# A change to a kernel

A Trainium2 kernel in raw Bass. Each change is traced through the code before it is run; then its result is given, and at the end why.

## The inputs

The reference program's inputs, by name, type and shape:

~~~text
x: float32 [32, 100, 256]
ctx_1024: float32 [32, 361, 256]
L0_xattn_Wq: float32 [256, 256]
L0_xattn_bq: float32 [256]
L0_xattn_Wkv: float32 [256, 512]
L0_xattn_bkv: float32 [512]
L0_ffn_centroids: float32 [8, 256]
L0_ffn_ln_g: float32 [8, 256]
L0_ffn_ln_b: float32 [8, 256]
L0_ffn_w1: float32 [8, 1024, 256]
L0_ffn_b1: float32 [8, 1024]
L0_ffn_w2: float32 [8, 256, 1024]
L0_ffn_b2: float32 [8, 256]
L1_xattn_Wq: float32 [256, 256]
L1_xattn_bq: float32 [256]
L1_xattn_Wk: float32 [256, 256]
L1_xattn_bk: float32 [256]
L1_xattn_Wv: float32 [256, 256]
L1_xattn_bv: float32 [256]
L1_xattn_Wo: float32 [256, 256]
L1_xattn_bo: float32 [256]
L1_xattn_g0: float32 [256]
L1_xattn_b0: float32 [256]
L1_xattn_g1: float32 [256]
L1_xattn_b1: float32 [256]
L1_ffn_Wg: float32 [8, 256]
L1_ffn_W1: float32 [8, 1024, 256]
L1_ffn_b1: float32 [8, 1024]
L1_ffn_Wo: float32 [256, 512]
L1_ffn_bo: float32 [256]
~~~

## The kernel

This version passes the check below. Parts that the changes do not touch are left out, as marked.

~~~python
from contextlib import ExitStack
import concourse.bass as bass
from concourse import mybir
ALU = mybir.AluOpType
ACT = mybir.ActivationFunctionType
F32 = mybir.dt.float32
BF16 = mybir.dt.bfloat16
F32R = mybir.dt.float32r
I32 = mybir.dt.int32
AX_X = mybir.AxisListType.X
NB, LQ, LK, D = 32, 100, 361, 256
DC = D // 128
LKP = LK + LK % 2
KTILES = [(0, 121), (121, 120), (241, 120)]
E = 8
F = 1024
FC = F // 128
GH = F // 2
TOK = NB * LQ
FLAT = TOK // 128
# ... lines 21 to 24 left out
NT1 = slot_tiles(2 * TOK)
NTMAX = 64
EARLY, LISTED = 4, 1
KEPT = {"before": [LQ, LQ], "ones": [128, 128], "run": [128, E, NB], "pref": [LQ, E], "tile_no": [128, NTMAX],
# ... lines 29 to 31 left out
        self.r, self.p, self.low = r, p, low
# ... lines 33 to 55 left out
def stage_semaphore(nc, sems, name):
    sems.append(nc.alloc_semaphore(name=name))
# ... lines 58 to 63 left out
        self.engine, self.sem, self.base, self.n = engine, sem, 0, 0
# ... lines 65 to 72 left out
def attention(nc, layer, t, env):
# ... lines 74 to 76 left out
    PER = DC * HT
# ... lines 78 to 80 left out
    NP = H // 2
# ... lines 82 to 89 left out
    def place(pos):
        r, t = pos // PER, pos % PER
        return slice(ROWS * r, ROWS * r + ROWS), t // HT, t % HT
    def head_at(pos):
        rows, chunk, m = place(pos)
# ... lines 95 to 97 left out
    with ExitStack() as ctx:
        def sb(name, shape, dt=F32):
            return ctx.enter_context(nc.sbuf_tensor(tag + name, shape, dt))
        def sem(name):
            return stage_semaphore(nc, sems, tag + name)
# ... lines 103 to 106 left out
        ident = sb("ident", [128, 128])
# ... lines 108 to 149 left out
        keep = sb("keep", [LQ, D])
        rows = sb("rows", [128, DC, E])
        if layer == 1:
# ... lines 153 to 159 left out
            gidx = [sb(f"gidx{p}", [LQ, 1], I32) for p in range(2)]
# ... lines 161 to 223 left out
        dve_turns = sem("dve_turns")
        pool_turns = env["pool_turns"]
# ... lines 226 to 234 left out
        gidx_ready = sem("gidx_ready")
        first = [(bq, t["bq"]), (bk, t["bk"]), (ident, t["ident"]), (wq, t["wq"])]
# ... lines 237 to 249 left out
        def _(sp):
# ... lines 251 to 257 left out
            def store(b):
                sp.wait_ge(keep_ready, b.count(1, 1))
                sp.dma_start(t["keep"][bass.ds(b.at * LQ, LQ), :], keep[:]).then_inc(keep_stored, 16)
                if layer == 1:
                    sp.wait_ge(x3_ready, b.count(1, 1))
                    sp.dma_start(t["x_rows"][bass.ds(b.at * LQ, LQ), :],
                                 X[0:LQ, bass.ds(b.at, 1), :].rearrange("q o d -> q (o d)")).then_inc(x_stored, 16)
# ... lines 265 to 299 left out
        def _(pe):
# ... lines 301 to 354 left out
            def score_rows(b, j):
# ... lines 356 to 361 left out
                for half in range(2):
                    rows, chunk, m = place(half * NP + j)
# ... lines 364 to 372 left out
            def scores(b, s):
# ... lines 374 to 382 left out
                for r in range(GROUPS):
                    rows = place(PER * r)[0]
                    nc.tensor.matmul(ST[0:n, r, 0:PER * LQ], ones_bf[rows, 0:n], MXM[rows, :, :, :],
                                     start=True, stop=False)
                for k, (K, Q) in enumerate(((KT[b.p], QM[b.p]), (KT[b.p], QL), (KL[b.p], QM[b.p]))):
                    for t in range(0, PER, HT):
                        for r in range(GROUPS):
                            rows, chunk, _ = place(PER * r + t)
# ... lines 391 to 439 left out
            def step(b, fr, ahead, back, tail):
                nxt, nxt2, prev = b.plus(1), b.plus(2), b.plus(-1)
                def rows_of(*pairs):
# ... lines 443 to 643 left out
        def _(pool):
# ... lines 645 to 694 left out
                nc.gpsimd.tensor_copy(gidx[b.p][:], env["slots"][:, bass.ds(b.at, 1)]).then_inc(gidx_ready, 1)
            def gather(b):
                pool.wait_ge(gidx_ready, b.count(1, 1))
                wait_apart()
                nc.gpsimd.indirect_dma_start(yg[b.p][:], None, t["ys"], bass.IndirectOffsetOnAxis(gidx[b.p][:], 0)
                                             ).then_inc(yg_loaded[b.p], 16)
# ... lines 701 to 735 left out
            def residual1(b):
                row = X[0:LQ, bass.ds(b.at, 1), :].rearrange("q o d -> q (o d)")
                pool.wait_ge(o3_ready, b.count(1, 1))
                nc.gpsimd.tensor_tensor(row, row, o3[:], ALU.add).then_inc(x3_ready, 1)
# ... lines 740 to 808 left out
        def _(dve):
            V_ = nc.vector
            link = Links(dve, dve_own[0])
            def wait_apart():
                dve.sem_inc(dve_turns, 1)
# ... lines 814 to 819 left out
            def variance(k, b):
# ... lines 821 to 825 left out
                V_.tensor_scalar(ve[k][:], mv[k][:, 1:2], LN_EPS, None, ALU.add).then_inc(var_ready[k], 1)
# ... lines 827 to 830 left out
            def input_stats(b):
                if layer == 1:
                    dve.wait_ge(yg_loaded[b.p], b.r * 16 + 16)
                    V_.scalar_tensor_tensor(xrow(b), yg[b.p][:], env["alpha"][:, bass.ds(b.at, 1)], xrow(b),
                                            ALU.mult, ALU.add).then_inc(x2_done, 1)
                    dve.wait_ge(x2_done, b.count(1, 1))
                norm_stats(0, b, xrow(b))
            def masked_queries(b):
                if b.low >= 2:
                    dve.wait_ge(st_ps, b.count(NS, -NS))
                for h in range(DC):
                    dve.wait_ge(qf_ready, b.count(DC, h + 1))
                    V_.tensor_tensor(
                        QM[b.p][:, h], qf[:, h, :].unsqueeze(1).to_broadcast([128, HT, LQ]),
                        mask[:].unsqueeze(2).to_broadcast([128, HT, LQ]), ALU.mult).then_inc(qm_ready, 1)
# ... lines 846 to 860 left out
            def normalise(b):
# ... lines 862 to 866 left out
                V_.tensor_tensor(o[:].rearrange("q (h d) -> q h d", h=H), mm[:, :, 0:HD],
                                 rs[:].unsqueeze(2).to_broadcast([LQ, H, HD]), ALU.mult).then_inc(norm_read, 1)
# ... lines 869 to 881 left out
            def shifted(out, k, shift):
                return V_.scalar_tensor_tensor(out, out, rstd[k][:], shift, ALU.mult, ALU.add)
# ... lines 884 to 887 left out
            def tail1c(b):
                rstd_of(1, b)
                shifted(o1[:], 1, b0b[:]).then_inc(o1_ready, 1)
# ... lines 891 to 906 left out
            def end1(b, part):
                if part == 0:
                    rstd_of(2, b)
                    shifted(o3[:], 2, b1b[:]).then_inc(o3_ready, 1)
# ... lines 911 to 985 left out
        link.sem, link.base, link.n = own[1], (i - LOOP_FROM // 2) * per, 0
# ... lines 987 to 989 left out
    link.sem, link.base, link.n = own[2], 0, 0
# ... lines 991 to 993 left out
def routing(nc, layer, t, env):
    NT = (NT0, NT1)[layer]
# ... lines 996 to 998 left out
    with ExitStack() as ctx:
        def sb(name, shape, dt=F32):
            return ctx.enter_context(nc.sbuf_tensor(tag + name, shape, dt))
        def sem(name):
            return stage_semaphore(nc, sems, tag + name)
        before, ones, run, pref, tile_no, tok_no, ident = (env["kept"][n] for n in KEPT)
# ... lines 1005 to 1018 left out
        val = [sb(f"val{k}", [LQ, NB]) for k in range(2)]
        den = sb("den", [LQ, NB])
# ... lines 1021 to 1024 left out
        seqs = sb("seqs", [LQ, 2, NB], BF16)
        in_row = [sb("in_row0", [LQ, 128, NB], BF16)]
        in_tile = [sb("in_tile0", [LQ, 3, NT, NB], BF16)]
        if layer == 0:
            rows_of = sb("rows_of", [LQ, 128, NB], BF16)
            tiles_of = sb("tiles_of", [LQ, NT, NB], BF16)
        else:
            spare = env["high"][0:LQ, EARLY:E].rearrange("q e c f -> q (e c f)").bitcast(BF16)
            ends = [0, 128 * NB, 128 * NB + NT * NB, 2 * 128 * NB + NT * NB, 2 * 128 * NB + 4 * NT * NB]
            rows_of, tiles_of, row1, tile1 = (spare[:, a:z] for a, z in zip(ends, ends[1:]))
            rows_of, row1 = (v.rearrange("q (r b) -> q r b", b=NB) for v in (rows_of, row1))
            tiles_of = tiles_of.rearrange("q (j b) -> q j b", b=NB)
            in_row.append(row1)
            in_tile.append(tile1.rearrange("q (a j b) -> q a j b", a=3, b=NB))
        tok_f = sb("tok_f", [128, NT])
# ... lines 1040 to 1047 stand in the diff
        flat_ps = sem("flat_ps")
        by_seq_ready = sem("by_seq_ready")
        by_seq_stored = sem("by_seq_stored")
# ... lines 1051 to 1053 left out
        act_done = sem("act_done")
        mask_ready = sem("mask_ready")
        counted = sem("counted")
# ... lines 1057 to 1063 stand in the diff
        def _(sp):
            for dst, src in consts:
                sp.dma_start(dst[:], src).then_inc(loaded, 16)
# ... lines 1067 to 1070 left out
            if layer == 1:
                sp.wait_ge(by_seq_ready, 1)
                sp.dma_start(t["lists"].rearrange("k b q -> b k q"), by_seq[:]).then_inc(by_seq_stored, 16)
                sp.wait_ge(by_seq_stored, 16)
                sp.dma_start(env["flat"][:], t["lists"].rearrange("k b q -> k (b q)").rearrange(
                    "k (p i) -> p k i", i=FLAT)).then_inc(flat_loaded, 16)
                sp.wait_ge(flat_loaded, 16)
        @block.scalar
        def _(act):
            act.wait_ge(act_ready, 1)
            if layer == 0:
                nc.scalar.activation(env["alpha"][:], top[:], ACT.Sigmoid).then_inc(act_done, 1)
            else:
                nc.scalar.activation(pr[:], w[:], ACT.Exp).then_inc(act_done, 1)
# ... lines 1085 to 1091 stand in the diff
            pe.wait_ge(mask_ready, 1)
            nc.tensor.matmul(PS[0:LQ, 0, 0:BE], before[:], MM[:].rearrange("q b e -> q (b e)"),
                             start=True, stop=True)
            nc.tensor.matmul(PS[:, 1, 0:BE], ones[0:LQ, :], MM[:].rearrange("q b e -> q (b e)"),
                             start=True, stop=True).then_inc(counted, 1)
# ... lines 1097 to 1104 stand in the diff
                for b in range(NB):
                    if b == NB // 2:
                        pe.wait_ge(slots_ready, 2 * k + 2)
                    last = nc.tensor.matmul(PS[:, 2, 0:2 * NT], in_row[k][:, :, b],
# ... lines 1109 to 1112 left out
        def _(dve):
# ... lines 1114 to 1124 left out
                link(V_.tensor_copy(env["tile_e"][:], fl[:]))
# ... lines 1126 to 1135 left out
            else:
# ... lines 1137 to 1146 left out
                link(V_.tensor_copy(val[1][:], top[:]))
                link(V_.tensor_tensor(MM[:], M[0][:], M[1][:], ALU.add))
                V_.tensor_tensor(den[:], val[0][:], val[1][:], ALU.add).then_inc(mask_ready, 1)
                dve.wait_ge(mask_ready, 1)
# ... lines 1151 to 1157 stand in the diff
            link(V_.tensor_tensor_scan(upto[:].rearrange("p e b -> p (e b)"), run[:].rearrange("p e b -> p (e b)"),
                                       tot[:].rearrange("p e b -> p (e b)"), 0.0, ALU.mult, ALU.add))
            link(V_.tensor_scalar(count[:], upto[:, :, NB - 1], 127.0, None, ALU.add))
# ... lines 1161 to 1165 left out
            link(V_.tensor_tensor(pos[:], PS[0:LQ, 0, 0:BE].rearrange("q (b e) -> q b e", e=E),
                                  upto[0:LQ].rearrange("q e b -> q b e"), ALU.add))
            link(V_.tensor_tensor(pos[:], pos[:], over_b(tbase, LQ), ALU.add))
            for k in range(layer + 1):
# ... lines 1170 to 1178 stand in the diff
                link(V_.tensor_copy(row_b[:], row_i[:]))
                if k == 0:
                    dve.wait_ge(loaded, 16 * len(consts))
                for half in range(2):
# ... lines 1183 to 1194 left out
            if layer == 1:
                for e in range(LISTED):
                    dve.wait_ge(high_ready, e + 1)
                    V_.tensor_tensor(env["low"][:, e], env["w1"][:, e], env["high"][:, e], ALU.subtract
                                     ).then_inc(env["split"], 1)
                dve.wait_ge(high_ready, EARLY)
# ... lines 1201 to 1211 stand in the diff
def expert_tiles(nc, t, env):
    NT = NT0
# ... lines 1214 to 1217 left out
    with ExitStack() as ctx:
        def sb(name, shape, dt=F32):
            return ctx.enter_context(nc.sbuf_tensor(tag + name, shape, dt))
        def sem(name):
            return stage_semaphore(nc, sems, tag + name)
        w2 = env["w1"][:].rearrange("p e c f -> p e (c f)")
        ident = env["kept"]["ident"]
        lng, lnb, b1, b2 = (dst for dst, _ in env["small"])
        small_loaded, SMALL = env["small_loaded"], 16 * len(env["small"])
        xs = [sb(f"xs{p}", [128, D]) for p in range(2)]
# ... lines 1228 to 1240 left out
        PY = ctx.enter_context(nc.psum_tensor(tag + "PY", [128, 2, 512], F32))
        rows_loaded = [sem(f"rows_loaded{p}") for p in range(2)]
        x_ps = sem("x_ps")
        xT_ready = sem("xT_ready")
        h_ps = sem("h_ps")
# ... lines 1246 to 1253 left out
        y_ready = sem("y_ready")
# ... lines 1255 to 1257 left out
            return engine.value_load(env["tile_e"][0:1, bass.ds(j, 1)], min_val=0, max_val=E - 1)
        @block.sync
        def _(sp):
            def up_weights(j, p, first):
                e = expert_of(sp, j)
                if not first:
                    sp.wait_ge(h_ps, j * 2 - 2)
                sp.dma_start(wS[p][:].rearrange("p c f -> p (c f)"),
                             t["w1"][:, bass.ds(e, 1)].rearrange("p o c f -> p (o c f)")).then_inc(w_staged[p], 16)
            def store(j, p):
                sp.wait_ge(y_ready, j + 1)
                sp.dma_start(t["ys"][bass.ds(j * 128, 128), :], y[p][:]).then_inc(y_stored[p], 16)
# ... lines 1270 to 1283 left out
        def _(pool):
            def gather(j):
                if j >= 2:
                    pool.wait_ge(x_ps, j - 1)
                nc.gpsimd.indirect_dma_start(xs[j % 2][:], None, t["keep"],
                                             bass.IndirectOffsetOnAxis(env["toks"][:, j:j + 1], 0)
                                             ).then_inc(rows_loaded[j % 2], 16)
# ... lines 1291 to 1304 left out
        def _(pe):
            def rows(j, p, r, first):
                pe.wait_ge(rows_loaded[p], r * 16 + 16)
# ... lines 1308 to 1312 left out
            def up(j, p, r, far):
# ... lines 1314 to 1318 left out
                for g in range(G):
# ... lines 1320 to 1323 left out
                    if g % 4 == 3:
                        last.then_inc(h_ps, 1)
            def down(j, p, far):
                pe.wait_ge(h_low_pool, j + 1)
                pe.wait_ge(w2_low_ready, j + 1)
                if far >= 2:
                    pe.wait_ge(y_ready, j - 1)
                steps = [(g, h, w) for g in range(G) for h, w in ((hT_high, w2_high), (hT_high, w2_low), (hT_low, w2_high))]
                for k, (g, h, w) in enumerate(steps):
                    last = nc.tensor.matmul(PY[:, p, 0:D], h[p][:, g, :], w[p][:, g, :],
                                            start=(k == 0), stop=(k == len(steps) - 1))
                last.then_inc(y_ps, 1)
# ... lines 1336 to 1353 left out
        def _(act):
            def hidden(j, p, far):
                e = expert_of(act, j)
                act.wait_ge(h_ps, j * 2 + 1)
# ... lines 1358 to 1363 left out
            def hidden_high(j, p):
                act.wait_ge(hT_act, j + 1)
                act.wait_ge(hT_dve, j + 1)
                nc.scalar.activation(hT_high[p][:].rearrange("p g q -> p (g q)"),
                                     hT[p][:].rearrange("p g q -> p (g q)"), ACT.Copy).then_inc(h_high, 1)
# ... lines 1369 to 1393 left out
        def _(dve):
            V_ = nc.vector
            def columns(j, first):
                e = expert_of(dve, j)
                dve.wait_ge(x_ps, j + 1)
                if not first:
                    dve.wait_ge(h_ps, j * 2)
                for c in range(DC):
                    a = V_.tensor_scalar(xT[:, c, :], PX[:, c * 128:(c + 1) * 128],
                                         lng[:, bass.ds(e * DC + c, 1)], lnb[:, bass.ds(e * DC + c, 1)],
                                         ALU.mult, ALU.add)
                a.then_inc(xT_ready, 1)
            def hidden(j, p, far):
                e = expert_of(dve, j)
                dve.wait_ge(h_ps, j * 2 + 2)
# ... lines 1409 to 1420 left out
            def finish(j, p, r, low):
# ... lines 1422 to 1426 left out
                V_.tensor_tensor(y[p][:], PY[:, p, 0:D], row, ALU.add).then_inc(y_ready, 1)
# ... lines 1428 to 1451 left out
    end_stage(nc, sems)
def gated_tiles(nc, t, env):
# ... lines 1454 to 1460 stand in the diff
    with ExitStack() as ctx:
        def sb(name, shape, dt=F32):
            return ctx.enter_context(nc.sbuf_tensor(tag + name, shape, dt))
        def sem(name):
            return stage_semaphore(nc, sems, tag + name)
        w1, high, low, b1, ident = env["w1"], env["high"], env["low"], env["second_buf"], env["kept"]["ident"]
# ... lines 1467 to 1482 stand in the diff
        PX = ctx.enter_context(nc.psum_tensor(tag + "PX", [128, 512], F32))
        PH = ctx.enter_context(nc.psum_tensor(tag + "PH", [128, 2, 2, 512], F32))
# ... lines 1485 to 1492 stand in the diff
        xT_ready = sem("xT_ready")
        high_ready = sem("high_ready")
        xr_loaded = [sem(f"xr_loaded{p}") for p in range(DEEP)]
        xr_ready = sem("xr_ready")
        h_ps = sem("h_ps")
        sig_in = sem("sig_in")
# ... lines 1499 to 1508 stand in the diff
        gT_sb = sem("gT_sb")
# ... lines 1510 to 1516 stand in the diff
        def expert_of(engine, j):
# ... lines 1518 to 1547 stand in the diff
            for p in range(DEEP):
# ... lines 1549 to 1582 stand in the diff
                pe.wait_ge(rows_loaded[p], r * 16 + 16)
                if not first:
# ... lines 1585 to 1588 left out
            def up(j, e, p, far):
# ... lines 1590 to 1598 left out
                last.then_inc(h_ps, 1)
# ... lines 1600 to 1606 left out
            with pe.Fori(1, (NT - 1) // DEEP) as i:
                for p in range(DEEP):
                    e = expert_of(pe, i * DEEP + p)
                    rows(i * DEEP + (p + 1), (p + 1) % DEEP, i + (p + 1) // DEEP, False)
                    up(i * DEEP + p, e, p % 2, 2)
            for j in range((NT - 1) // DEEP * DEEP, NT):
                e = expert_of(pe, j)
# ... lines 1614 to 1643 stand in the diff
                act.wait_ge(sig_in, j + 1)
                if not first:
                    act.wait_ge(h_ready, j)
                nc.scalar.activation(sg[:], ab[:, GH:F], ACT.Sigmoid).then_inc(sig_done, 1)
            def high_columns(j, p, first):
                act.wait_ge(x_ps, j + 1)
                if not first:
                    act.wait_ge(h_ps, j - 1)
                nc.scalar.activation(xTh[p][:].rearrange("p c q -> p (c q)"), PX[:, 0:D], ACT.Copy).then_inc(xT_high, 1)
            for e in range(EARLY, E):
                nc.scalar.activation(high[:, e], w1[:, e], ACT.Copy).then_inc(high_ready, 1)
# ... lines 1655 to 1664 left out
                    sigmoid(i * 2 + p, False)
            for j in range((NT - 2) // 2 * 2, NT):
# ... lines 1667 to 1695 stand in the diff
            def columns(j, p, first):
                dve.wait_ge(xT_high, j + 1)
                if not first:
                    dve.wait_ge(h_ps, j - 1)
                V_.tensor_tensor(xTl[p][:].rearrange("p c q -> p (c q)"), PX[:, 0:D],
                                 xTh[p][:].rearrange("p c q -> p (c q)"), ALU.subtract).then_inc(xT_ready, 1)
            def split(e):
                if e >= EARLY:
                    dve.wait_ge(high_ready, e + 1 - EARLY)
                V_.tensor_tensor(low[:, e], w1[:, e], high[:, e], ALU.subtract).then_inc(env["split"], 1)
            def biased(j, p, first):
                e = expert_of(dve, j)
                bias = b1[:, bass.ds(e, 1), :].rearrange("p o f -> p (o f)")
                dve.wait_ge(h_ps, j + 1)
                if not first:
                    dve.wait_ge(h_ready, j)
                V_.tensor_tensor(ab[:, GH:F], PH[:, p, 1, :], bias[:, GH:F], ALU.add).then_inc(sig_in, 1)
                V_.tensor_tensor(ab[:, 0:GH], PH[:, p, 0, :], bias[:, 0:GH], ALU.add).then_inc(h_read, 1)
            def gated(j, p, r, first):
                dve.wait_ge(h_read, j + 1)
                dve.wait_ge(sig_done, j + 1)
# ... lines 1717 to 1734 stand in the diff
            dve.wait_ge(ssum_ready, 1)
            columns(0, 0, True)
            columns(1, 1, True)
# ... lines 1738 to 1784 stand in the diff
            return ctx.enter_context(nc.sbuf_tensor(name, shape, dt))
        X = sb("X", [128, NB, D])
# ... lines 1787 to 1802 stand in the diff
            io = {"x": t["x"], "ctx": t["ctx"], "keep": t["keep"], "x_rows": t["x_rows"], "ys": t.get("ys"),
                  "w1": t["E1_w1"] if layer else t["E0_w2"].rearrange("p e (c g) d -> p e c (g d)", c=DC)}
            env["slots"] = slots[0]
            attention(nc, layer, {**consts, **io, **mine}, env)
            env["slots"] = slots
            mine = {n[3:]: a for n, a in t.items() if n.startswith(f"E{layer}_")}
            with ExitStack() as inner:
                if layer == 0:
                    second = None
                    env["second"] = []
                    places = [inner.enter_context(nc.sbuf_tensor(f"e0_{n}", shape, F32)) for n, shape in (
                        ("lng", [128, E * DC]), ("lnb", [128, E * DC]), ("b1", [128, E * FC]), ("b2", [128, E, D]))]
                    sources = (mine["lng"], mine["lnb"], mine["b1"], mine["b2"].partition_broadcast(128))
                    env["small"] = [(p[:], s) for p, s in zip(places, sources)]
                    env["small_loaded"] = inner.enter_context(nc.semaphore("small_loaded0"))
                else:
# ... lines 1819 to 1824 stand in the diff
                env["second_buf"] = second
                env["second_loaded"] = inner.enter_context(nc.semaphore(f"second_loaded{layer}"))
                shared = {n: t[n] for n in ("keep", "gated", "out_rows", "x_rows", "lists")}
                routing(nc, layer, {**consts, **shared}, env)
# ... lines 1829 to 1833 left out
def constants():
# ... lines 1835 to 1837 left out
    rows = np.ones((128, 1), np.float32)
    half = mybir.dt.np(BF16)
    each = np.ones((LQ, 1, NB), half)
    return {
# ... lines 1842 to 1844 left out
        "run": np.tile((np.arange(NB) > 0).astype(np.float32), (128, E, 1)),
        "pref": rows[0:LQ] * (E - np.arange(E, dtype=np.float32)),
        "tile_no": rows * np.arange(NTMAX, dtype=np.float32),
# ... lines 1848 to 1853 stand in the diff
def layouts(a):
    import numpy as np
    def chunks(w):
        return w.reshape(-1, 128, w.shape[-1]).transpose(1, 0, 2)
    def columns(v):
        return v.reshape(-1, 128).T
# ... lines 1860 to 1895 left out
~~~

## The check

Each version is built for the chip and then run in the instruction-level simulator with its race detector on. The run must end, and the outputs must be finite and agree with the reference within bounds. A version can fail by a data race, a semaphore race, a deadlock, NaN or inf, wrong values, a read of memory that it has not written, or a refusal by the build. The simulator fills memory that was never written with NaN and refuses most reads of bytes that still belong to an earlier tile.

## Change 1, to the kernel above

~~~diff
--- before.py
+++ after.py
@@ -1040,8 +1040,10 @@
         seq_f = sb("seq_f", [128, NT])
         if layer == 1:
             second = sb("second_choice", [128, NT])
-            by_token = sb("by_token", [LQ, 4, NB])
-            by_seq = sb("by_seq", [NB, 4, LQ])
+            by_token = sb("by_token", [LQ, 2, NB])
+            by_seq = sb("by_seq", [NB, 2, LQ])
+            seq_1 = sb("seq_1", [128, NT])
+            tok_1 = sb("tok_1", [128, NT])
         PS = ctx.enter_context(nc.psum_tensor(tag + "PS", [128, 4, 512], F32))
         loaded = sem("loaded")
         flat_ready = sem("flat_ready")
@@ -1057,7 +1059,7 @@
         slots_ready = sem("slots_ready")
         listed = sem("listed")
         high_ready = sem("high_ready")
-        consts = [(rows_of, t["rows_of"]), (tiles_of, t["tiles_of"][:, 0:NT]), (seqs, t["seqs"])]
+        consts = [(rows_of, t["rows_of"]), (tiles_of, t["tiles_of"][:, 0:NT]), (seqs, t["seqs_up" if layer else "seqs"])]
         block = ctx.enter_context(nc.Block())
         AFF = env["aff"]
         @block.sync
@@ -1085,7 +1087,7 @@
                 for e in range(EARLY):
                     nc.scalar.activation(env["high"][:, e], env["w1"][:, e], ACT.Copy).then_inc(high_ready, 1)
                 act.wait_ge(flat_ps, 1)
-                nc.scalar.activation(by_seq[:].rearrange("b k q -> b (k q)"), PS[0:NB, 3, 0:4 * LQ], ACT.Copy
+                nc.scalar.activation(by_seq[:].rearrange("b k q -> b (k q)"), PS[0:NB, 3, 0:2 * LQ], ACT.Copy
                                      ).then_inc(by_seq_ready, 1)
         @block.tensor
         def _(pe):
@@ -1097,8 +1099,8 @@
             for k in range(layer + 1):
                 pe.wait_ge(slots_ready, 2 * k + 1)
                 if k == 1:
-                    pe.wait_ge(flat_ready, 4)
-                    for a in range(4):
+                    pe.wait_ge(flat_ready, 2)
+                    for a in range(2):
                         last = nc.tensor.transpose(PS[0:NB, 3, a * LQ:(a + 1) * LQ], by_token[:, a, :],
                                                    ident[0:LQ, 0:LQ])
                     last.then_inc(flat_ps, 1)
@@ -1151,7 +1153,7 @@
                 link(V_.tensor_scalar(den[:], den[:], 1e-9, None, ALU.add))
                 link(V_.reciprocal(den[:], den[:]))
                 for k in range(2):
-                    V_.tensor_tensor(by_token[:, 2 + k, :], val[k][:], den[:], ALU.mult).then_inc(flat_ready, 1)
+                    V_.tensor_tensor(by_token[:, k, :], val[k][:], den[:], ALU.mult).then_inc(flat_ready, 1)
                 dve.wait_ge(flat_ready, 2)
             dve.wait_ge(counted, 1)
             link(V_.tensor_copy(tot[:].rearrange("p e b -> p b e"), PS[:, 1, 0:BE].rearrange("p (b e) -> p b e", e=E)))
@@ -1170,9 +1172,6 @@
                 link(V_.tensor_tensor(w[:], pos[:], M[k][:], ALU.mult))
                 link(V_.tensor_reduce(den[:], w[:], AX_X, ALU.add))
                 link(V_.tensor_copy(env["slots"][k][:], den[:]))
-                if layer == 1:
-                    V_.tensor_copy(by_token[:, k, :], den[:]).then_inc(flat_ready, 1)
-                    dve.wait_ge(flat_ready, 3 + k)
                 link(V_.tensor_scalar(tile_i[:], env["slots"][k][:], 7, None, ALU.logical_shift_right))
                 link(V_.tensor_scalar(row_i[:], env["slots"][k][:], 127, None, ALU.bitwise_and))
                 link(V_.tensor_copy(tile_b[:], tile_i[:]))
@@ -1201,11 +1200,18 @@
             dve.wait_ge(listed, 1)
             link(V_.tensor_copy(seq_f[:], PS[:, 2, 0:NT]))
             if layer == 1:
-                link(V_.tensor_scalar(second[:], seq_f[:], float(NB), None, ALU.is_ge))
-                link(V_.scalar_tensor_tensor(seq_f[:], second[:], float(-NB), seq_f[:], ALU.mult, ALU.add))
-            link(V_.tensor_copy(tok_f[:], PS[:, 2, NT:2 * NT]))
-            link(V_.scalar_tensor_tensor(tok_f[:], seq_f[:], float(LQ), tok_f[:], ALU.mult, ALU.add))
-            link(V_.tensor_copy(env["toks"][:, 0:NT], tok_f[:]))
+                link(V_.tensor_scalar(second[:], seq_f[:], float(NB + 1), None, ALU.is_ge))
+                link(V_.scalar_tensor_tensor(seq_1[:], second[:], float(-NB), seq_f[:], ALU.mult, ALU.add))
+                link(V_.tensor_copy(tok_1[:], PS[:, 2, NT:2 * NT]))
+                link(V_.scalar_tensor_tensor(tok_f[:], seq_1[:], float(LQ), tok_1[:], ALU.mult, ALU.add))
+                link(V_.tensor_scalar(tok_f[:], tok_f[:], float(-LQ), 0.0, ALU.add, ALU.max))
+                link(V_.tensor_copy(env["toks"][:, 0:NT], tok_f[:]))
+                link(V_.scalar_tensor_tensor(tok_f[:], seq_f[:], float(LQ), tok_1[:], ALU.mult, ALU.add))
+                link(V_.tensor_copy(env["places"][:, 0:NT], tok_f[:]))
+            else:
+                link(V_.tensor_copy(tok_f[:], PS[:, 2, NT:2 * NT]))
+                link(V_.scalar_tensor_tensor(tok_f[:], seq_f[:], float(LQ), tok_f[:], ALU.mult, ALU.add))
+                link(V_.tensor_copy(env["toks"][:, 0:NT], tok_f[:]))
             if layer == 0:
                 dve.wait_ge(act_done, 1)
     end_stage(nc, sems)
@@ -1454,7 +1460,7 @@
     NT = NT1
     G = GH // 128
     DEEP = 4
-    RING = 4
+    BLOCKS = (0, 1, 2, 4, 8, 16, FLAT)
     FIRST = 3
     tag = "g1_"
     sems = []
@@ -1467,16 +1473,20 @@
         wo = sb("wo", [128, G, D])
         b2 = sb("b2", [128, D])
         ssum = sb("ssum", [128, FLAT])
-        where = sb("where", [128, 2, FLAT], I32)
-        gidx = [sb(f"gidx{p}", [128, 1], I32) for p in range(DEEP)]
         xs = [sb(f"xs{p}", [128, D]) for p in range(DEEP)]
         xTh = [sb(f"xTh{p}", [128, DC, 128], F32R) for p in range(2)]
         xTl = [sb(f"xTl{p}", [128, DC, 128], F32R) for p in range(2)]
         ab = sb("ab", [128, F])
         sg = sb("sg", [128, GH])
-        hs = [sb(f"hs{p}", [128, GH]) for p in range(2)]
-        GR = [w1[:, p, 0, :].rearrange("q (k f) -> q k f", k=2) for p in range(RING)]
-        comb = [sb(f"comb{p}", [128, GH]) for p in range(2)]
+        hs = [sb(f"hs{p}", [128, GH]) for p in range(DEEP)]
+        early = w1[:].rearrange("q (k e) c f -> q k (e c f)", k=2).rearrange("q k (i f) -> q k i f", f=GH)
+        late = nc.alloc_sbuf_tensor_at(tag + "late", [128, 2, FLAT - 16, GH], F32, offset=env["high_at"])
+        def rows_at(k, b, n=1):
+            return early[:, k, b:b + n, :] if b < 16 else late[:, k, b - 16:b - 16 + n, :]
+        def row_at(k, b):
+            return rows_at(k, b).rearrange("q o f -> q (o f)")
+        def block_of(b):
+            return max(i for i in range(len(BLOCKS) - 1) if BLOCKS[i] <= b)
         xr = [sb(f"xr{p}", [128, D]) for p in range(DEEP)]
         gT = [sb(f"gT{p}", [128, G, 128]) for p in range(2)]
         y = [sb(f"y{p}", [128, D]) for p in range(DEEP)]
@@ -1485,8 +1495,6 @@
         PT = ctx.enter_context(nc.psum_tensor(tag + "PT", [128, 512], F32))
         PY = ctx.enter_context(nc.psum_tensor(tag + "PY", [128, 2, 512], F32))
         small_loaded = sem("small_loaded")
-        turns = env["pool_turns"]
-        gidx_ready = sem("gidx_ready")
         rows_loaded = [sem(f"rows_loaded{p}") for p in range(DEEP)]
         x_ps = sem("x_ps")
         xT_high = sem("xT_high")
@@ -1499,10 +1507,9 @@
         h_read = sem("h_read")
         sig_done = sem("sig_done")
         h_ready = sem("h_ready")
-        g_stored = [sem(f"g_stored{p}") for p in range(2)]
+        g_stored = [sem(f"g_stored{p}") for p in range(DEEP)]
         ssum_ready = sem("ssum_ready")
-        where_ready = sem("where_ready")
-        g_loaded = [sem(f"g_loaded{p}") for p in range(RING)]
+        g_loaded = [sem(f"g_loaded{i}") for i in range(len(BLOCKS) - 1)]
         part_ready = sem("part_ready")
         comb_ready = sem("comb_ready")
         gT_ps = sem("gT_ps")
@@ -1510,7 +1517,6 @@
         y_ps = sem("y_ps")
         y_ready = sem("y_ready")
         y_stored = [sem(f"y_stored{p}") for p in range(DEEP)]
-        dve_turns = sem("dve_turns")
         small = [(wo, t["wo"]), (b2, t["b2"].partition_broadcast(128))]
         SMALL = 16 * len(small)
         block = ctx.enter_context(nc.Block())
@@ -1518,30 +1524,26 @@
             return engine.value_load(env["tile_e"][0:1, bass.ds(j, 1)], min_val=0, max_val=E - 1)
         @block.sync
         def _(sp):
-            def store(j, p):
-                sp.wait_ge(h_ready, j + 1)
-                sp.dma_start(t["gated"][bass.ds(j * 128, 128), :], hs[p][:]).then_inc(g_stored[p], 16)
             def load_x(b, p):
-                sp.dma_start(xr[p][:], t["x_rows"].rearrange("(p i) d -> p i d", i=FLAT)[:, bass.ds(b, 1), :].rearrange(
+                sp.dma_start(xr[p][:], t["x_rows"].rearrange("(p i) d -> p i d", i=FLAT)[:, b:b + 1, :].rearrange(
                     "p o d -> p (o d)")).then_inc(xr_loaded[p], 16)
             for dst, src in small:
                 sp.dma_start(dst[:], src).then_inc(small_loaded, 16)
             for p in range(DEEP):
                 load_x(p, p)
-            with sp.Fori(0, NT // 2) as i:
-                for p in range(2):
-                    store(i * 2 + p, p)
-            for j in range(NT // 2 * 2, NT):
-                store(j, j % 2)
+            for p in range(DEEP):
+                sp.wait_ge(g_stored[p], 16 * len(range(p, NT, DEEP)))
+            sp.wait_ge(sig_done, NT)
+            sp.wait_ge(h_ps, NT)
+            for i, (b, end) in enumerate(zip(BLOCKS, BLOCKS[1:])):
+                for k in range(2):
+                    rows = t["gated"][LQ + k * TOK:LQ + (k + 1) * TOK].rearrange("(p i) f -> p i f", i=FLAT)
+                    sp.dma_start(rows_at(k, b, end - b), rows[:, b:end]).then_inc(g_loaded[i], 16)
             def store_out(b, p):
                 sp.wait_ge(y_ready, b + 1)
-                sp.dma_start(t["out_rows"].rearrange("(p i) d -> p i d", i=FLAT)[:, bass.ds(b, 1), :].rearrange(
+                sp.dma_start(t["out_rows"].rearrange("(p i) d -> p i d", i=FLAT)[:, b:b + 1, :].rearrange(
                     "p o d -> p (o d)"), y[p][:]).then_inc(y_stored[p], 16)
-            with sp.Fori(0, FLAT // DEEP - 1) as i:
-                for p in range(DEEP):
-                    store_out(i * DEEP + p, p)
-                    load_x(i * DEEP + (p + DEEP), p)
-            for b in range((FLAT // DEEP - 1) * DEEP, FLAT):
+            for b in range(FLAT):
                 store_out(b, b % DEEP)
                 if b + DEEP < FLAT:
                     load_x(b + DEEP, b % DEEP)
@@ -1549,34 +1551,22 @@
                 sp.wait_ge(y_stored[p], 16 * len(range(p, FLAT, DEEP)))
         @block.gpsimd
         def _(pool):
-            def gather(j, p, first):
-                if not first:
+            def gather(j):
+                if j >= DEEP:
                     pool.wait_ge(x_ps, j - (DEEP - 1))
-                pool.sem_inc(turns, 1)
-                nc.gpsimd.tensor_copy(gidx[p][:], env["toks"][:, bass.ds(j, 1)]).then_inc(gidx_ready, 1)
-                pool.wait_ge(gidx_ready, j + 1)
-                pool.sem_inc(turns, 1)
-                nc.gpsimd.indirect_dma_start(xs[p][:], None, t["keep"], bass.IndirectOffsetOnAxis(gidx[p][:], 0)
-                                             ).then_inc(rows_loaded[p], 16)
-            def pair_of_rows(b):
-                if b >= RING:
-                    pool.wait_ge(comb_ready, b - RING + 1)
-                for k in range(2):
-                    nc.gpsimd.indirect_dma_start(GR[b % RING][:, k], None, t["gated"],
-                                                 bass.IndirectOffsetOnAxis(where[:, k, b:b + 1], 0)
-                                                 ).then_inc(g_loaded[b % RING], 16)
+                nc.gpsimd.indirect_dma_start(xs[j % DEEP][:], None, t["keep"],
+                                             bass.IndirectOffsetOnAxis(env["toks"][:, j:j + 1], 0)
+                                             ).then_inc(rows_loaded[j % DEEP], 16)
+            def place(j):
+                pool.wait_ge(h_ready, j + 1)
+                nc.gpsimd.indirect_dma_start(t["gated"], bass.IndirectOffsetOnAxis(env["places"][:, j:j + 1], 0),
+                                             hs[j % DEEP][:], None).then_inc(g_stored[j % DEEP], 16)
             for j in range(DEEP):
-                gather(j, j, True)
-            with pool.Fori(1, NT // DEEP) as i:
-                for p in range(DEEP):
-                    gather(i * DEEP + p, p, False)
-            for j in range(NT // DEEP * DEEP, NT):
-                gather(j, j % DEEP, False)
-            pool.wait_ge(g_stored[0], 16 * ((NT + 1) // 2))
-            pool.wait_ge(g_stored[1], 16 * (NT // 2))
-            pool.wait_ge(where_ready, 1)
-            for b in range(FLAT):
-                pair_of_rows(b)
+                gather(j)
+            for j in range(NT):
+                if j + DEEP < NT:
+                    gather(j + DEEP)
+                place(j)
         @block.tensor
         def _(pe):
             def rows(j, p, r, first):
@@ -1614,30 +1604,27 @@
                 if j + 1 < NT:
                     rows(j + 1, (j + 1) % DEEP, (j + 1) // DEEP, False)
                 up(j, e, j % 2, 2)
-            def turn(b, p, low):
+            def turn(b):
                 pe.wait_ge(comb_ready, b + 1)
-                if low >= 1:
+                if b >= 1:
                     pe.wait_ge(gT_sb, b)
                 for g in range(G):
-                    last = nc.tensor.transpose(PT[:, g * 128:(g + 1) * 128], comb[p][:, g * 128:(g + 1) * 128], ident[:])
+                    last = nc.tensor.transpose(PT[:, g * 128:(g + 1) * 128], row_at(0, b)[:, g * 128:(g + 1) * 128], ident[:])
                 last.then_inc(gT_ps, 1)
-            def down(b, p, low):
+            def down(b):
+                p = b % 2
                 pe.wait_ge(gT_sb, b + 1)
-                if low >= 2:
+                if b >= 2:
                     pe.wait_ge(y_ready, b - 1)
                 for g in range(G):
                     last = nc.tensor.matmul(PY[:, p, 0:D], gT[p][:, g, :], wo[:, g, :],
                                             start=(g == 0), stop=(g == G - 1))
                 last.then_inc(y_ps, 1)
-            turn(0, 0, 0)
-            for b in range(2):
-                turn(b + 1, 1 - b, 1)
-                down(b, b, b)
-            with pe.Fori(1, FLAT // 2) as i:
-                for p in range(2):
-                    turn(i * 2 + (p + 1), 1 - p, 2)
-                    down(i * 2 + p, p, 2)
-            down(FLAT - 1, (FLAT - 1) % 2, 2)
+            turn(0)
+            for b in range(FLAT):
+                if b + 1 < FLAT:
+                    turn(b + 1)
+                down(b)
         @block.scalar
         def _(act):
             def sigmoid(j, first):
@@ -1667,29 +1654,21 @@
                 if j + 2 < NT:
                     high_columns(j + 2, j % 2, False)
                 sigmoid(j, False)
-            def shared(b, p, r):
-                act.wait_ge(g_loaded[p], r * 32 + 32)
-                nc.scalar.activation(GR[p][:, 1, :], GR[p][:, 1, :], ACT.Copy, scale=share1[:, bass.ds(b, 1)]
-                                     ).then_inc(part_ready, 1)
-            def turned(b, p, far):
+            share1 = env["flat"][:, 1, :]
+            def shared(b):
+                act.wait_ge(g_loaded[block_of(b)], 32)
+                nc.scalar.activation(row_at(1, b), row_at(1, b), ACT.Copy, scale=share1[:, b:b + 1]).then_inc(part_ready, 1)
+            def turned(b):
                 act.wait_ge(gT_ps, b + 1)
-                if far >= 2:
+                if b >= 2:
                     act.wait_ge(y_ps, b - 1)
-                nc.scalar.activation(gT[p][:].rearrange("p g q -> p (g q)"), PT[:], ACT.Copy).then_inc(gT_sb, 1)
-            share1 = env["flat"][:, 3, :]
-            shared(0, 0, 0)
-            shared(1, 1, 0)
-            for b in range(DEEP):
-                shared(b + 2, (b + 2) % RING, (b + 2) // RING)
-                turned(b, b % 2, b)
-            with act.Fori(1, (FLAT - 2) // DEEP) as i:
-                for p in range(DEEP):
-                    shared(i * DEEP + (p + 2), (p + 2) % RING, i + (p + 2) // RING)
-                    turned(i * DEEP + p, p % 2, 2)
-            for b in range((FLAT - 2) // DEEP * DEEP, FLAT):
+                nc.scalar.activation(gT[b % 2][:].rearrange("p g q -> p (g q)"), PT[:], ACT.Copy).then_inc(gT_sb, 1)
+            shared(0)
+            shared(1)
+            for b in range(FLAT):
                 if b + 2 < FLAT:
-                    shared(b + 2, (b + 2) % RING, (b + 2) // RING)
-                turned(b, b % 2, 2)
+                    shared(b + 2)
+                turned(b)
         @block.vector
         def _(dve):
             V_ = nc.vector
@@ -1717,18 +1696,12 @@
                 if not first:
                     dve.wait_ge(g_stored[p], r * 16)
                 V_.tensor_tensor(hs[p][:], ab[:, 0:GH], sg[:], ALU.mult).then_inc(h_ready, 1)
-            def shifted(b, p, r):
-                dve.wait_ge(xr_loaded[p], r * 16 + 16)
-                dve.sem_inc(dve_turns, 1)
-                V_.scalar_tensor_tensor(xr[p][:], b2[:], ssum[:, bass.ds(b, 1)], xr[p][:], ALU.mult, ALU.add
-                                        ).then_inc(xr_ready, 1)
             def tile(j, p, r, far, last):
-                biased(j, p, far == 0)
+                biased(j, p % 2, far == 0)
                 if not last:
-                    columns(j + 2, p, False)
-                gated(j, p, r, far < 2)
-            V_.tensor_copy(where[:], env["flat"][:, 0:2, :]).then_inc(where_ready, 1)
-            V_.tensor_tensor(ssum[:], env["flat"][:, 2, :], env["flat"][:, 3, :], ALU.add).then_inc(ssum_ready, 1)
+                    columns(j + 2, p % 2, False)
+                gated(j, p, r, far < DEEP)
+            V_.tensor_tensor(ssum[:], env["flat"][:, 0, :], env["flat"][:, 1, :], ALU.add).then_inc(ssum_ready, 1)
             for e in range(LISTED, FIRST):
                 split(e)
             dve.wait_ge(small_loaded, SMALL)
@@ -1738,47 +1711,40 @@
             for e in range(FIRST, E):
                 split(e)
             dve.wait_ge(env["second_loaded"], 16 * len(env["second"]))
-            for j in range(2):
+            for j in range(DEEP):
                 tile(j, j, 0, j, False)
-            with dve.Fori(1, (NT - 2) // 2) as i:
-                for p in range(2):
-                    tile(i * 2 + p, p, i, 2, False)
-            for j in range((NT - 2) // 2 * 2, NT):
-                tile(j, j % 2, j // 2, 2, j + 2 >= NT)
-            def combine(b, p, r, far):
+            with dve.Fori(1, (NT - 2) // DEEP) as i:
+                for p in range(DEEP):
+                    tile(i * DEEP + p, p, i, DEEP, False)
+            for j in range((NT - 2) // DEEP * DEEP, NT):
+                tile(j, j % DEEP, j // DEEP, DEEP, j + 2 >= NT)
+            share0 = env["flat"][:, 0, :]
+            def combine(b):
                 dve.wait_ge(part_ready, b + 1)
-                if far >= 2:
-                    dve.wait_ge(gT_ps, b - 1)
-                dve.sem_inc(dve_turns, 1)
-                V_.scalar_tensor_tensor(comb[p % 2][:], GR[p][:, 0, :], share0[:, bass.ds(b, 1)], GR[p][:, 1, :],
+                V_.scalar_tensor_tensor(row_at(0, b), row_at(0, b), share0[:, b:b + 1], row_at(1, b),
                                         ALU.mult, ALU.add).then_inc(comb_ready, 1)
-            def total(b, p, r, far):
-                shifted(b, p, r)
+            def total(b):
+                p, r = b % DEEP, b // DEEP
+                dve.wait_ge(xr_loaded[p], r * 16 + 16)
+                V_.scalar_tensor_tensor(xr[p][:], b2[:], ssum[:, b:b + 1], xr[p][:], ALU.mult, ALU.add
+                                        ).then_inc(xr_ready, 1)
                 dve.wait_ge(y_ps, b + 1)
-                if far >= DEEP:
+                if r >= 1:
                     dve.wait_ge(y_stored[p], r * 16)
                 dve.wait_ge(xr_ready, b + 1)
-                V_.tensor_tensor(y[p][:], PY[:, p % 2, 0:D], xr[p][:], ALU.add).then_inc(y_ready, 1)
-            share0 = env["flat"][:, 2, :]
-            combine(0, 0, 0, 0)
-            combine(1, 1, 0, 1)
-            for b in range(DEEP):
-                combine(b + 2, (b + 2) % RING, (b + 2) // RING, 2)
-                total(b, b, 0, b)
-            with dve.Fori(1, (FLAT - 2) // DEEP) as i:
-                for p in range(DEEP):
-                    combine(i * DEEP + (p + 2), (p + 2) % RING, i + (p + 2) // RING, 2)
-                    total(i * DEEP + p, p, i, DEEP)
-            for b in range((FLAT - 2) // DEEP * DEEP, FLAT):
+                V_.tensor_tensor(y[p][:], PY[:, b % 2, 0:D], xr[p][:], ALU.add).then_inc(y_ready, 1)
+            combine(0)
+            combine(1)
+            for b in range(FLAT):
                 if b + 2 < FLAT:
-                    combine(b + 2, (b + 2) % RING, (b + 2) // RING, 2)
-                total(b, b % DEEP, b // DEEP, DEEP)
+                    combine(b + 2)
+                total(b)
     end_stage(nc, sems)
 def program(nc, t):
     t["keep"] = nc.dram_tensor("keep_rows", (TOK, D), F32, kind="Internal").ap()
-    t["gated"] = nc.dram_tensor("gated_rows", (NT1 * 128, GH), F32, kind="Internal").ap()
+    t["gated"] = nc.dram_tensor("gated_rows", (LQ + 2 * TOK, GH), F32, kind="Internal").ap()
     t["x_rows"] = nc.dram_tensor("x_rows", (TOK, D), F32, kind="Internal").ap()
-    t["lists"] = nc.dram_tensor("lists", (4, NB, LQ), F32, kind="Internal").ap()
+    t["lists"] = nc.dram_tensor("lists", (2, NB, LQ), F32, kind="Internal").ap()
     t["out_rows"] = t["out"].rearrange("b q d -> (b q) d")
     with ExitStack() as ctx:
         def sb(name, shape, dt=F32):
@@ -1787,16 +1753,17 @@
         affs = sb("affs", [LQ, NB, E])
         kept = {n: sb(f"kept_{n}", shape) for n, shape in KEPT.items()}
         alpha = sb("alpha", [LQ, NB])
-        flat = sb("flat", [128, 4, FLAT])
+        flat = sb("flat", [128, 2, FLAT])
         slots = [sb(f"slots{k}", [LQ, NB], I32) for k in range(2)]
         toks = sb("toks", [128, NTMAX], I32)
+        places = sb("places", [128, NTMAX], I32)
         tile_e = sb("tile_e", [128, NTMAX], I32)
         pool_turns = ctx.enter_context(nc.semaphore("pool_turns"))
         env = {"pool_turns": pool_turns, "kept": kept, "X": X, "aff": affs, "alpha": alpha, "flat": flat,
-               "slots": slots, "toks": toks, "tile_e": tile_e}
+               "slots": slots, "toks": toks, "places": places, "tile_e": tile_e}
         env["w1_at"] = (nc.sbuf_base + 31) // 32 * 32
         env["w1"] = sb("w1", [128, E, DC, F])
-        consts = {n: t[n] for n in (*KEPT, "rows_of", "tiles_of", "seqs")}
+        consts = {n: t[n] for n in (*KEPT, "rows_of", "tiles_of", "seqs", "seqs_up")}
         for layer in range(2):
             ys = nc.dram_tensor("tile_rows", (NT0 * 128, D), F32, kind="Internal").ap() if layer == 0 else None
             mine = {n[3:]: a for n, a in t.items() if n.startswith(f"A{layer}_")}
@@ -1819,6 +1786,7 @@
                     second = X[:].rearrange("p b d -> p (b d)").rearrange("p (e f) -> p e f", e=E)
                     env["second"] = [(second, mine["b1"].partition_broadcast(128))]
                     env["small"] = []
+                    env["high_at"] = (nc.sbuf_base + 31) // 32 * 32
                     env["high"] = inner.enter_context(nc.sbuf_tensor("w1_high", [128, E, DC, F], F32R))
                     env["low"] = nc.alloc_sbuf_tensor_at("w1_low", [128, E, DC, F], F32R, offset=env["w1_at"])
                     env["split"] = inner.enter_context(nc.semaphore("w1_split"))
@@ -1848,6 +1816,7 @@
         "rows_of": np.arange(128).astype(half)[None, :, None] * each,
         "tiles_of": np.arange(NTMAX).astype(half)[None, :, None] * each,
         "seqs": np.arange(2 * NB).astype(half).reshape(1, 2, NB) * np.ones((LQ, 1, 1), half),
+        "seqs_up": (1 + np.arange(2 * NB)).astype(half).reshape(1, 2, NB) * np.ones((LQ, 1, 1), half),
         "tok_no": q[:, None].astype(np.float32),
         "A0_mask": (p[:, None] % ROWS // 16 == np.arange(ROWS // 16)[None, :]).astype(np.float32),
     }
~~~

### Trace

1. The diff, hunk by hunk.
   - Routing buffers: `by_token` and `by_seq` shrink from 4 to 2 planes; `seq_1` and `tok_1` are new; layer 1 loads `seqs_up`.
   - Routing ACT/PE: `by_seq` copies `2 * LQ` columns of PS bank 3; two transposes follow `flat_ready` 2.
   - Routing DVE: shares go to planes 0 and 1, slots are no longer exported, and `toks` and the new `places` are computed.
   - Gated buffers: `hs` becomes 4 deep, `comb`, `where` and `gidx` go, and `early` (over w1) and `late` (over high) appear.
   - Gated semaphores: `g_stored` has 4 entries, `g_loaded` 6; the turn and gidx semaphores go.
   - Gated SP: block loads replace gathers. Pool: gathers by `toks`, scatters by `places`.
   - Gated PE/ACT/DVE: the second half is unrolled and works in place; the tile loop steps by 4.
   - Program: `gated` has `LQ + 2 * TOK` rows, `lists` and `flat` have 2 planes, and `places`, `high_at` and `seqs_up` are added.

2. Is the encoded list right? `seqs_up` holds 1..64, exact in bf16. First choice of sequence b gives 1+b, second gives 33+b, and an empty slot gives 0. `second` tests `>= 33`, so `seq_1` is 1..32 or 0. `toks` is `seq_1*100 + tok - 100`, clamped by `max 0.0`: b=0, q=5 gives 5; b=31, q=99 gives 3199; empty gives 0. `places` is `seq_f*100 + tok`: b=0, q=0, k=0 gives 100; the maximum is 6499, inside 6500 rows. `seq_f` is not overwritten, and `tok_f` is rewritten only after its linked copy. The filling of `in_tile` is left out; its shape and the `seqs` name are unchanged.

3. Flat path. `flat_ready` receives two increments, and DVE and PE both wait for 2. The transposes fill columns 0..199 of bank 3, ACT copies 200, and `lists` is (2, 32, 100). `flat` is read as planes 0 and 1, matching `share0`, `share1` and `ssum`. No reader of plane 2 or 3 remains in the printed lines.

4. Do the loads find what the scatters wrote? `t["gated"][LQ + k*TOK : ...]` viewed as `(p i)` with i=25 gives row 100 + 3200k + 25p + i. The flat token is 25p+i = 100b+q, the same numbering as `x_rows`. Every token has one slot per choice, so rows 100..6499 are all written. SP waits for the full number of stores of each of the four `g_stored` semaphores before reading. Rows 1..99 stay unwritten but are never read.

5. Aliasing. `early` is 2*16*512*4 = 65536 bytes, exactly w1's 8*2*1024*4. Its memory is also `low`. `late` is 2*9*512*4 = 36864 bytes inside the 65536 of `high`. `high_at` uses the rounding already used for `w1_at`, taken just before the allocation. Can a late matmul still read `low` or `high`? `sp.wait_ge(h_ps, NT)` closes it. DVE's splits come before its tiles on a strict FIFO engine, and `h_ready` leads to `g_stored`. ACT's high copies are covered by `high_ready`. The bias is in `X`, untouched. Blocks (0,1,2,4,8,16,25) never straddle 16; b=15 is early and b=16 is late index 0.

6. The tile loop. NT1's helper is left out; NT = 57 serves as an example. Tiles 0..3 run first, Fori covers i=1..12 (tiles 4..51), and the tail is 52..56. `p % 2` matches PH and xTl parity since DEEP is even. At j=4, `gated` waits `g_stored[0] >= 16`, the store of tile 0; at j=30, p=2, r=7 it waits 112, seven stores (2, 6, ..., 26); at j=56 it waits 224, fourteen stores. Each store on one semaphore is issued only after the previous one was waited on by DVE, so increments are not confused. `columns(j+2)` reaches at most 53 in the Fori.

7. Pool progress. gathers 0..3, then gather(4) on `x_ps >= 1`, then place(0) on `h_ready >= 1`. PE needs gather(4) for its fifth tile; it follows only x_ps 1. gather(5) waits behind place(0), which needs h_ready 1 from tile 0. Tile 4 on DVE needs place(0), already possible. gather(56) comes in iteration 52. There is no cycle. `xs` reuse is held by `x_ps >= j-3`. The removed gidx wait guarded only the removed copy; `toks` and `places` come from the previous stage, and the same direct form of index is used in `expert_tiles`.

8. Combination half. SP puts two DMAs on each `g_loaded[i]`; ACT waits 32, the full count, and DVE inherits it by `part_ready`. ACT scales row_at(1,b) in place, and DVE writes row_at(0,b) in place, elementwise on one address. PE reads after `comb_ready`. No row is reused, so dropping the `gT_ps` wait from `combine` is covered. PT: turn(b) waits gT_sb b. gT: turned(b) waits y_ps b-1, so down(b-2) is over. PY: down(b) waits y_ready b-1. For b=0: shared 0,1,2, turn(0), turned(0), turn(1), down(0), total(0) all progress; b=12 follows the same counts; at b=24 no further turn or shared is issued.

9. `xr` and `y`. load_x(b+4) follows `y_ready >= b+1`, whose add read xr. total(b) waits xr_loaded r*16+16: for b=24, p=0, r=6 that is 112, seven loads. y[0] waits 96 there, six stores. The final SP waits are 112, 96, 96, 96. The xr write is followed by `wait_ge(xr_ready, b + 1)` before its read. The dropped turns fed no printed wait in this stage.

10. Space. `flat` loses 200 bytes and `places` adds 256, so attention grows by about 64 bytes after rounding; its total cannot be formed. In the gated stage `hs` gains 4096, `comb` gives back 4096, and `where` and `gidx` go. Routing shrinks. Operands are legal: no Pool or DMA access touches PSUM, and the scatter is on Pool as indirect DMA requires.

11. Do scatters overlap one another? Empty slots all have place 0, so within one DMA row 0 repeats. The Trainium skill's DMA page says each duplicate goes out on its own and one lands; row 0 is never read, so values are safe. Across DMAs, place(j) and place(j+1) have no completion wait between them; place(j) and place(j+4) are ordered. Trailing tiles can both write row 0 while in flight. That is an unordered write pair in DRAM on a padding row. Real rows are distinct, so everything that is read is ordered. Whether a detector counts such data-dependent rows cannot be settled from the printed lines.

12. Weighing. Counts, aliases, values and progress all close. The riskiest new aliasing access is the block load over `low` and `high`, closed by `sp.wait_ge(h_ps, NT)` with the `g_stored` waits. The remaining exposure is the padding row of step 11, which would be a data race if the indirect writes are compared. It cannot alter an output, and the forecast leans narrowly to a pass.

Verdict before the run: it passes the check (chance of passing: 60 in 100).

### Result

The version failed with a data race.

~~~text
RaceCondition: Single-core race (core 0)
WRITE(gated_rows) without proper synchronization with prior op WRITE(gated_rows) that updates g1_g_stored1 to 224, but this WRITE only waited on g1_g_stored1 >= 208 since its last clear or decrement (96 increments before that are not counted). Both are SDMA packets (numbered per (queue, engine) ring, over the whole run, in the order their producers registered them): prior is packets on SWDGE queue 0 (qPoolDynamic) engines 0,1,2,3,4,5,6,7,8,9,10,11,12,13,14,15 (#174 on engine 0); current is packets on SWDGE queue 0 (qPoolDynamic) engines 0,1,2,3,4,5,6,7,8,9,10,11,12,13,14,15 (#175 on engine 0): [cut]
Prior Instruction I-11452 :  PL DMACopy out=[dt.float32@gated_rows_set:[[512, 6500], [1, 512]]] in=[dt.float32@g1_hs1_set:[[512, 128], [1, 512]], dt.int32@places_set+53:[[64, 128], [1, 1]], R[Pool_last_index_11450]] queue=qPoolDynamic mode=Copy oob_is_err=True cce_op=AluOpType.bypass single_packet=False ant_dge_precooked=False  update:S[g1_g_stored1]+=16
Current Instruction I-11456 :  PL DMACopy out=[dt.float32@gated_rows_set:[[512, 6500], [1, 512]]] in=[dt.float32@g1_hs2_set:[[512, 128], [1, 512]], dt.int32@places_set+54:[[64, 128], [1, 1]], R[Pool_last_index_11454]] queue=qPoolDynamic mode=Copy oob_is_err=True cce_op=AluOpType.bypass single_packet=False ant_dge_precooked=False  update:S[g1_g_stored2]+=16
~~~

## Trying a fix

Step 11 found it: `place(53)` raises `g1_g_stored1` to 224 and `place(54)` waited only for 208, so both may write row 0 together. Empty slots need a row per tile: `tile_no` is below 64 and real places start at 100, so a maximum supplies it without serialising scatters.

~~~diff
--- before.py
+++ after.py
@@ -1208,4 +1208,5 @@
                 link(V_.tensor_copy(env["toks"][:, 0:NT], tok_f[:]))
                 link(V_.scalar_tensor_tensor(tok_f[:], seq_f[:], float(LQ), tok_1[:], ALU.mult, ALU.add))
+                link(V_.tensor_tensor(tok_f[:], tok_f[:], tile_no[:, 0:NT], ALU.max))
                 link(V_.tensor_copy(env["places"][:, 0:NT], tok_f[:]))
             else:
~~~

An empty slot of tile j now goes to row j, so two scatters share no row, while real places of 100 and above are unchanged and row j is never read. No buffer or semaphore is added, and the new instruction is linked. Repeats inside one scatter remain, though the run did not stop on them. The risks are a left-out use of `link` or `tile_no`, and a second fault in the combination half. Chance of passing: 82 in 100.

The patched version passed the check.

The pass confirms that the only conflict the check found was the row shared by different tiles; the patched version was not run on a chip. The maximum cures that: padding of tile j goes to row j, below the first row read, and every real place stays. It adds one linked DVE instruction and no wait between scatters. Empty slots of one tile still share a row inside one scatter; nobody reads that row, and neither run stopped on it.

## Why change 1 failed

The check fails a version for a data race, whether or not anybody reads the bytes. The Trainium skill's DMA page gives the rule for two DMAs on one queue: the queue does not order their writes. On a chip no output would suffer, since reads start at row `LQ` and real places are unique and at least 100. Before the change, the store to `bass.ds(j * 128, 128)` gave each tile its own rows.

The trace in hindsight. Step 11 found the fault and then said that whether a detector counts such rows "cannot be settled from the printed lines". The check is printed: a data race fails, and no exemption is stated for bytes that nobody reads. Step 12 turned the finding into a narrow pass on the argument that "It cannot alter an output", which answers the chip question and not the check. The rule and the scatter lines were enough to lean towards a data race.

The numbers of steps 2, 5, 6 and 9 that matter here recount correctly: the places range of real slots 100 to 6499, 65536 bytes for `early`, `g_stored` waits of 16, 112 and 224, `xr_loaded` 112, and final `y_stored` 112, 96, 96, 96.

To carry over. When contiguous stores become indirect scatters, work out which row the padding slots name and whether two DMAs in flight can share it. A dump row that nobody reads still fails this race check when two DMAs in flight write it, unless those DMAs are ordered or each is given its own row.
